# A change to a kernel

A Trainium2 kernel in Tile for eight cores. Each change is traced through the code before it is run; then its result is given, and at the end why.

## The inputs

From the reference program:

~~~python
kernel_name = 'mk_vit_tower_cls_d1_tok_img2048_r4_cd61d4'
~~~

The reference program's inputs, by name, type and shape, before any split over the cores:

~~~text
x: bfloat16 [16, 256, 64, 2]
cls_tok: bfloat16 [1, 1, 512]
L0_tok_log_dt: bfloat16 [256]
L0_tok_B_ri: bfloat16 [256, 64, 2]
L0_tok_inv_A_real: bfloat16 [256, 64]
L0_tok_A_imag: bfloat16 [256, 64]
L0_attn_gamma: bfloat16 [512]
L0_attn_beta: bfloat16 [512]
L0_attn_W_in: bfloat16 [512, 384]
L0_attn_b_in: bfloat16 [384]
L0_attn_W_out: bfloat16 [128, 512]
L0_attn_b_out: bfloat16 [512]
L0_attn_W_skip: bfloat16 [512, 512]
L0_attn_b_skip: bfloat16 [512]
L0_ffn_gate_w: bfloat16 [512, 8]
L0_ffn_w_gate: bfloat16 [8, 512, 352]
L0_ffn_w_up: bfloat16 [8, 512, 352]
L0_ffn_w_down: bfloat16 [8, 352, 512]
L0_ffn_sw_gate: bfloat16 [512, 704]
L0_ffn_sw_up: bfloat16 [512, 704]
L0_ffn_sw_down: bfloat16 [704, 512]
~~~

## The kernel

This version passes the check below. Parts that the changes do not touch are left out, as marked.

~~~python
from concourse import mybir, bass
from concourse.masks import make_identity
F32 = mybir.dt.float32
BF16 = mybir.dt.bfloat16
U32 = mybir.dt.uint32
I32 = mybir.dt.int32
ALU = mybir.AluOpType
ACTF = mybir.ActivationFunctionType
AX = mybir.AxisListType
_R = ("core_a", "core_b", "hbm")
def input_shard_spec():
    return {
        "x": (None, _R, None, None),
        "L0_tok_log_dt": (_R,),
        "L0_tok_B_ri": (_R, None, None),
        "L0_tok_inv_A_real": (_R, None),
        "L0_tok_A_imag": (_R, None),
    }
def kernel(tc, ins, outs):
    nc = tc.nc
    V, S, G, T = nc.vector, nc.scalar, nc.gpsimd, nc.tensor
    out = outs[0]
# ... lines 23 to 26 left out
    with es:
        cp = es.enter_context(tc.sbuf_pool(name="const", bufs=1))
        wk = es.enter_context(tc.sbuf_pool(name="work", bufs=2))
        pgu = es.enter_context(tc.psum_pool(name="pgu", bufs=4))
        py_ = es.enter_context(tc.psum_pool(name="py", bufs=2))
        pm = es.enter_context(tc.psum_pool(name="pm", bufs=2))
# ... lines 33 to 36 left out
        def ps(shape, dt=F32):
            return pm.tile(shape, dt, name="pm", tag="pm")
        def acc(shape, dt=F32):
            return pgu.tile(shape, dt, name="pgu", tag="pgu")
        def psy(shape, dt=F32):
            return py_.tile(shape, dt, name="py", tag="py")
        par = tp.tile([16, 4, 2, 64], BF16, name="par")
        br = tp.tile([16, 2, 64, 2], BF16, name="br")
        ldt = tp.tile([16, 2], BF16, name="ldt")
        nc.sync.dma_start(out=par[:, 0], in_=ins["L0_tok_inv_A_real"].rearrange("(a g) n -> g a n", a=2))
        with nc.allow_non_contiguous_dma(reason="64 bytes"):
            nc.scalar.dma_start(out=ldt[:], in_=ins["L0_tok_log_dt"].rearrange("(a g) -> g a", a=2))
        nc.sync.dma_start(out=par[:, 1], in_=ins["L0_tok_A_imag"].rearrange("(a g) n -> g a n", a=2))
        nc.scalar.dma_start(out=br[:], in_=ins["L0_tok_B_ri"].rearrange("(a g) n r -> g a n r", a=2))
        xt = tp.tile([128, 4, 128], BF16, name="xt")
        nc.sync.dma_start(out=xt[:], in_=ins["x"].rearrange("c h n r -> (c h) (n r)").rearrange("(i p) f -> p i f", p=128))
        vec = cp.tile([23, 128], BF16, name="vec")
        vrows = [("L0_attn_gamma", 0, 4), ("L0_attn_beta", 4, 8), ("L0_attn_b_in", 8, 11), ("L0_attn_b_out", 15, 19), ("L0_attn_b_skip", 19, 23)]
        for name, r0, r1 in vrows:
            nc.scalar.dma_start(out=vec[r0:r1, :], in_=ins[name].rearrange("(k p) -> k p", p=128))
        nc.scalar.dma_start(out=vec[11:15, :], in_=ins["cls_tok"].rearrange("a b (k p) -> (a b k) p", p=128))
        b12 = cp.tile([2, 512], BF16, name="b12")
        nc.scalar.dma_start(out=b12[0:1], in_=ins["L0_attn_b_out"][:].unsqueeze(0))
        nc.scalar.dma_start(out=b12[1:2], in_=ins["L0_attn_b_skip"][:].unsqueeze(0))
        ident = cp.tile([128, 128], BF16, name="ident")
        make_identity(nc, ident[:])
        mhalf = cp.tile([128, 8], F32, name="mhalf")
        G.memset(mhalf[:], -0.5)
        junk = cp.tile([128, 1], F32, name="junk")
        S.activation(junk[:], mhalf[:, 0:1], ACTF.Exp)
        win = ap.tile([128, 4, 384], BF16, name="win")
        nc.sync.dma_start(out=win[:], in_=ins["L0_attn_W_in"].rearrange("(k p) s -> p k s", p=128))
        wskip = ap.tile([128, 4, 512], BF16, name="wskip")
        nc.sync.dma_start(out=wskip[:], in_=ins["L0_attn_W_skip"].rearrange("(k p) s -> p k s", p=128))
        wout = ap.tile([128, 512], BF16, name="wout")
        nc.sync.dma_start(out=wout[:], in_=ins["L0_attn_W_out"][:, :])
        gw = cp.tile([128, 4, 8], BF16, name="gw")
        nc.sync.dma_start(out=gw[:], in_=ins["L0_ffn_gate_w"].rearrange("(k p) s -> p k s", p=128))
        cwg = ap.tile([128, 4, 352], BF16, name="cwg")
        cwu = ap.tile([128, 4, 352], BF16, name="cwu")
        cwd = ap.tile([128, 3, 512], BF16, name="cwd")
        csg = ap.tile([128, 4, 88], BF16, name="csg")
        csu = ap.tile([128, 4, 88], BF16, name="csu")
        csd = ap.tile([88, 512], BF16, name="csd")
# ... lines 81 to 89 left out
        swg = cp.tile([128, 4, 704], BF16, name="swg")
        nc.sync.dma_start(out=swg[:], in_=ins["L0_ffn_sw_gate"].rearrange("(k p) s -> p k s", p=128))
        swu = cp.tile([128, 4, 704], BF16, name="swu")
        nc.sync.dma_start(out=swu[:], in_=ins["L0_ffn_sw_up"].rearrange("(k p) s -> p k s", p=128))
        wg = cp.tile([128, 8, 4, 352], BF16, name="wg")
        wu = cp.tile([128, 8, 4, 352], BF16, name="wu")
        wd = cp.tile([128, 8, 3, 512], BF16, name="wd")
        swd = cp.tile([128, 6, 512], BF16, name="swd")
# ... lines 98 to 109 left out
        ldtb = tp.tile([16, 2, 64], BF16, name="ldtb")
        S.copy(ldtb[:], ldt[:].unsqueeze(2).to_broadcast([16, 2, 64]))
        T.transpose(pP[:, 4], ldtb[:].rearrange("g a n -> g (a n)"), ident[0:16, 0:16])
        for k in range(2, 4):
            T.transpose(pP[:, k], par[:, k].rearrange("g a n -> g (a n)"), ident[0:16, 0:16])
        sm = tp.tile([128, 24, 16], F32, name="sm")
        AR, DT, AI, BR, BI, ZR, ZI, U1, ZI2, U2, DEN, Q, GR, GI, A1, A2, B1, B2, ZQ = range(19)
        f = lambda k: sm[:, k]
        S.activation(f(DT), pP[:, 4], ACTF.Exp)
        S.activation(f(AR), pP[:, 0], ACTF.Exp)
        V.tensor_copy(f(AI), pP[:, 1])
        S.copy(sm[:, BR:BI + 1], pP[:, 2:4])
        S.activation(junk[:], mhalf[:, 0:1], ACTF.Silu)
        V.scalar_tensor_tensor(f(ZR), f(AR), -0.5, f(DT), ALU.mult, ALU.mult)
        V.scalar_tensor_tensor(f(ZI), f(AI), 0.5, f(DT), ALU.mult, ALU.mult)
        V.tensor_scalar(f(U1), f(ZR), -1.0, 1.0, ALU.mult, ALU.add)
# ... lines 126 to 132 left out
        va = tp.tile([128, 2, 17, 16], F32, name="va")
        G.memset(va[:, 0, 0], 1.0)
        G.memset(va[:, 1, 0], 0.0)
        V.tensor_mul(va[:, 0, 1], f(ZQ), f(DEN))
        V.scalar_tensor_tensor(va[:, 1, 1], f(ZI), 2.0, f(DEN), ALU.mult, ALU.mult)
        def cmul(eng, o, a, b_re, b_im, J, tag):
            t1 = tp.tile([128, 2, J, 16], F32, name="cm1" + tag, tag="cm1" + tag, bufs=2)
            t2 = tp.tile([128, 2, J, 16], F32, name="cm2" + tag, tag="cm2" + tag, bufs=2)
            bb = lambda z: z.unsqueeze(1).unsqueeze(1).to_broadcast([128, 2, J, 16])
            eng.tensor_tensor(t1[:], a, bb(b_re), ALU.mult)
            eng.tensor_tensor(t2[:], a, bb(b_im), ALU.mult)
            eng.tensor_tensor(o[:, 0], t1[:, 0], t2[:, 1], ALU.subtract)
            eng.tensor_tensor(o[:, 1], t1[:, 1], t2[:, 0], ALU.add)
        for k in (1, 2, 4, 8):
            cmul(V, va[:, :, k + 1:2 * k + 1], va[:, :, 1:k + 1], va[:, 0, k], va[:, 1, k], k, "v")
        vab = tp.tile([128, 2, 16, 16], BF16, name="vab")
        S.copy(vab[:], va[:, :, 0:16])
        vb = tp.tile([128, 2, 9, 16], F32, name="vb")
        S.copy(vb[:, :, 0], va[:, :, 0])
        V.tensor_copy(vb[:, :, 1], va[:, :, 16])
        for k in (1, 2, 4):
            cmul(V, vb[:, :, k + 1:2 * k + 1], vb[:, :, 1:k + 1], vb[:, 0, k], vb[:, 1, k], k, "v")
        vbb = tp.tile([128, 2, 8, 16], BF16, name="vbb")
        S.copy(vbb[:], vb[:, :, 0:8])
        G.tensor_tensor(f(Q), f(DT), f(DEN), ALU.mult)
        G.tensor_tensor(f(A1), f(BR), f(U1), ALU.mult)
        G.tensor_tensor(f(A2), f(BI), f(ZI), ALU.mult)
        G.tensor_tensor(f(B1), f(BR), f(ZI), ALU.mult)
        G.tensor_tensor(f(B2), f(BI), f(U1), ALU.mult)
        G.tensor_tensor(f(GR), f(A1), f(A2), ALU.subtract)
        G.tensor_tensor(f(GI), f(B1), f(B2), ALU.add)
        v0 = tp.tile([128, 2, 4, 16], F32, name="v0")
        G.tensor_tensor(f(Q), f(Q), f(Q), ALU.add) if False else G.tensor_scalar(f(Q), f(Q), 2.0, None, ALU.mult)
        G.tensor_tensor(v0[:, 0, 0], f(GR), f(Q), ALU.mult)
        G.tensor_tensor(v0[:, 1, 0], f(GI), f(Q), ALU.mult)
        for k in range(3):
            cmul(G, v0[:, :, k + 1:k + 2], v0[:, :, k:k + 1], vb[:, 0, 8], vb[:, 1, 8], 1, "g")
        v0b = tp.tile([128, 3, 4, 16], BF16, name="v0b")
        S.copy(v0b[:, 0:2], v0[:])
        S.activation(v0b[:, 2], v0[:, 1], ACTF.Copy, scale=-1.0)
        pC = acc([128, 4, 2, 4, 32], BF16)
        for i in range(4):
            for r in range(2):
                src = xt[:, i].rearrange("p (n r) -> p r n", r=2)[:, r]
                for a in range(2):
                    T.transpose(pC[64 * a:64 * a + 64, i, r].rearrange("p c h -> p (c h)"), src, ident[:])
        ct = tp.tile([128, 2, 16, 16], BF16, name="ct")
        for a in range(2):
            for r in range(2):
                S.copy(ct[64 * a:64 * a + 64, r].rearrange("p (i c) g -> p i c g", i=4),
                       pC[64 * a:64 * a + 64, :, r, :, 16 * a:16 * a + 16])
        v1 = [tp.tile([128, 2, 8, 16, 8], BF16, name=f"v1{gh}") for gh in range(2)]
        wc = [tp.tile([128, 4, 2, 16, 8], BF16, name=f"wc{gh}") for gh in range(2)]
        hT = ap.tile([128, 4, 16, 32], BF16, name="hT")
        pks = {}
        fl = lambda z: z.rearrange("p a i g -> p (a i) g")
        def gen_w(gh):
            gs = slice(8 * gh, 8 * gh + 8)
            w1 = tp.tile([128, 4, 2, 16, 8], BF16, name="w1", tag="w1")
            w2 = tp.tile([128, 4, 2, 16, 8], BF16, name="w2", tag="w2")
            cb = fl(ct[:, :, :, gs]).unsqueeze(1).to_broadcast([128, 4, 32, 8])
            vv = lambda q: v0b[:, q, :, gs].unsqueeze(2).to_broadcast([128, 4, 32, 8])
            V.tensor_tensor(w1[:].rearrange("p l a c g -> p l (a c) g"), cb, vv(0), ALU.mult)
            V.tensor_tensor(w2[:].rearrange("p l a c g -> p l (a c) g"), cb, vv(2), ALU.mult)
            V.tensor_tensor(wc[gh][:, :, 0], w1[:, :, 0], w2[:, :, 1], ALU.add)
            V.tensor_tensor(wc[gh][:, :, 1], w2[:, :, 0], w1[:, :, 1], ALU.subtract)
        def gen_v(gh):
            gs = slice(8 * gh, 8 * gh + 8)
            for jh in range(2):
                js = slice(4 * jh, 4 * jh + 4)
                t1 = tp.tile([128, 4, 2, 16, 8], BF16, name="vt1", tag="vt1", bufs=2)
                t2 = tp.tile([128, 4, 2, 16, 8], BF16, name="vt2", tag="vt2", bufs=2)
                va_ = fl(vab[:, :, :, gs]).unsqueeze(1).to_broadcast([128, 4, 32, 8])
                vv = lambda q: vbb[:, q, js, gs].unsqueeze(2).to_broadcast([128, 4, 32, 8])
                V.tensor_tensor(t1[:].rearrange("p l a c g -> p l (a c) g"), va_, vv(0), ALU.mult)
                V.tensor_tensor(t2[:].rearrange("p l a c g -> p l (a c) g"), va_, vv(1), ALU.mult)
                V.tensor_tensor(v1[gh][:, 0, js], t1[:, :, 0], t2[:, :, 1], ALU.subtract)
                V.tensor_tensor(v1[gh][:, 1, js], t1[:, :, 1], t2[:, :, 0], ALU.add)
        def k_mm(gh):
            for a in range(2):
                pk = acc([128, 8, 4, 16])
# ... lines 214 to 231 left out
        vcol = cp.tile([128, 23], F32, name="vcol")
        S.copy(vcol[:], pv[:, 0:23])
        betab = cp.tile([128, 4], BF16, name="betab")
        S.copy(betab[:], pv[:, 4:8])
        pbi = ps([128, 3])
        for j in range(3):
            for k in range(4):
                T.matmul(pbi[:, j:j + 1], lhsT=win[:, k, 128 * j:128 * j + 128], rhs=betab[:, k:k + 1], start=(k == 0), stop=(k == 3))
        binc = cp.tile([128, 3], F32, name="binc")
        S.copy(binc[:], pbi[:])
        G.tensor_tensor(binc[:], binc[:], vcol[:, 8:11], ALU.add)
        hb0 = cp.tile([128, 1], F32, name="hb0")
        G.tensor_scalar(hb0[:], binc[:, 0:1], 0.5, None, ALU.mult)
        wing = win
        for k in range(4):
            G.tensor_scalar(wing[:, k], win[:, k], vcol[:, k:k + 1], None, ALU.mult)
        ones = cp.tile([128, 128], BF16, name="ones")
        G.memset(ones[:], 1.0)
        mean = cp.tile([128, 128], F32, name="mean")
        G.memset(mean[:], 1.0 / 512)
        onef = cp.tile([128, 128], F32, name="onef")
        G.memset(onef[:], 1.0)
        iota8 = cp.tile([128, 8], F32, name="iota8")
        G.iota(iota8[:], [[1, 8]], base=0, channel_multiplier=0, allow_small_or_imprecise_dtypes=True)
        EPS = 1e-5
        def small(shape, dt=F32):
            small.n += 1
            return ap.tile(shape, dt, name=f"cl{small.n}")
        small.n = 0
        def allsum(x, w):
            p = ps([128, 1])
            for k in range(4):
                T.matmul(p[:], lhsT=w[:], rhs=x[:, k:k + 1], start=(k == 0), stop=(k == 3))
            r = small([128, 1])
            S.copy(r[:], p[:])
            return r
        def center(x):
            m = allsum(x, mean)
            d = small([128, 4])
            G.tensor_scalar(d[:], x, m[:, 0:1], None, ALU.subtract)
            d2 = small([128, 4])
            G.tensor_tensor(d2[:], d[:], d[:], ALU.mult)
            return d, allsum(d2, mean)
        clsc = vcol[:, 11:15]
        d, v = center(clsc)
        q = small([128, 2])
        G.tensor_scalar(q[:, 0:1], v[:], 1.0 + EPS, EPS * EPS, ALU.mult, ALU.add)
        G.tensor_scalar(q[:, 1:2], v[:], EPS, None, ALU.add)
        rq = small([128, 2])
        G.tensor_tensor(rq[:], q[:], mhalf[:, 0:2], ALU.pow)
        x2c = small([128, 4], BF16)
        x1c = small([128, 4], BF16)
        G.tensor_scalar(x2c[:], d[:], rq[:, 0:1], None, ALU.mult)
        G.tensor_scalar(x1c[:], d[:], rq[:, 1:2], None, ALU.mult)
        pgc = ps([128, 3])
        for j in range(3):
            for k in range(4):
# ... lines 289 to 305 left out
        for r0 in (11, 15, 19):
# ... lines 307 to 319 left out
        def top2(lg, nt, pool, tag):
            mx = pool.tile([128, nt, 8], F32, name="mx" + tag, tag="mx" + tag)
            ix = pool.tile([128, nt, 8], U32, name="ix" + tag, tag="ix" + tag)
            for j in range(nt):
                V.max(mx[:, j], lg[:, j])
                V.max_index(ix[:, j], mx[:, j], lg[:, j])
            ixf = pool.tile([128, nt, 2], F32, name="ixf" + tag, tag="ixf" + tag)
            V.tensor_copy(ixf[:], ix[:, :, 0:2])
            m12 = pool.tile([128, nt, 2, 8], BF16, name="m12" + tag, tag="m12" + tag)
            V.tensor_tensor(m12[:], iota8[:].unsqueeze(1).unsqueeze(1).to_broadcast([128, nt, 2, 8]), ixf[:].unsqueeze(3).to_broadcast([128, nt, 2, 8]), ALU.is_equal)
            return m12, mx
        def weights(eng, lg, mx, m12, nt, pool, tag, out_):
            dl = pool.tile([128, nt, 9], F32, name="dl" + tag, tag="dl" + tag)
            tt = pool.tile([128, nt, 9], F32, name="tt" + tag, tag="tt" + tag)
            ex = pool.tile([128, nt, 9], F32, name="ex" + tag, tag="ex" + tag)
            sm_ = pool.tile([128, nt], F32, name="sm" + tag, tag="sm" + tag)
            cm = pool.tile([128, nt, 8], F32, name="cm" + tag, tag="cm" + tag)
            eng.tensor_tensor(dl[:, :, 0:8], lg, mx[:, :, 0:1].to_broadcast([128, nt, 8]), ALU.subtract)
            eng.tensor_tensor(dl[:, :, 8], mx[:, :, 1], mx[:, :, 0], ALU.subtract)
            S.activation(tt[:], dl[:], ACTF.Tanh, scale=0.5)
            eng.tensor_scalar(ex[:], tt[:], -1.0, 1.0, ALU.mult, ALU.add)
            V.reciprocal(ex[:], ex[:])
            eng.tensor_scalar(tt[:], tt[:], 1.0, None, ALU.add)
            eng.tensor_tensor(ex[:], tt[:], ex[:], ALU.mult)
            V.tensor_reduce(sm_[:], ex[:, :, 0:8], AX.X, ALU.add)
            V.reciprocal(sm_[:], sm_[:])
            eng.tensor_tensor(cm[:], ex[:, :, 8:9].to_broadcast([128, nt, 8]), m12[:, :, 1], ALU.mult)
            eng.tensor_tensor(cm[:], cm[:], m12[:, :, 0], ALU.add)
            eng.tensor_tensor(out_, cm[:], sm_[:].unsqueeze(2).to_broadcast([128, nt, 8]), ALU.mult)
# ... lines 349 to 353 left out
        CH = (0, 128, 224)
        SCH = (0, 128, 256, 384, 512, 576)
        pc1, pc2 = ps([128, 4]), ps([128, 4])
        for hc in range(4):
# ... lines 358 to 371 left out
        G.tensor_tensor(gcl[0:88, 3:4], sc[0:88, 3:4], uc[0:88, 3:4], ALU.mult)
        pdc = ps([128, 4])
        for o in range(4):
            for hc in range(3):
                T.matmul(pdc[:, o:o + 1], lhsT=cwd[:, hc, 128 * o:128 * o + 128], rhs=gcl[:, hc:hc + 1], start=(hc == 0), stop=False)
            T.matmul(pdc[:, o:o + 1], lhsT=csd[:, 128 * o:128 * o + 128], rhs=gcl[0:88, 3:4], start=False, stop=True)
        mine = [ap.tile([128, 20], F32, name=f"mine{a}") for a in range(2)]
        every = [ap.tile([128, 8, 20], F32, name=f"every{a}") for a in range(2)]
        G.memset(mine[0][:, 16:20], 0.0)
        S.copy(mine[1][:, 16:20], pdc[:])
        stri = cp.tile([128, 128], BF16, name="stri")
        G.affine_select(out=stri[:], in_=ones[:], pattern=[[1, 128]], compare_op=ALU.is_gt, fill=0.0, base=0, channel_multiplier=-1)
        iota = cp.tile([128, 128, 8], BF16, name="iota")
        G.iota(iota[:], [[1, 128], [0, 8]], base=0, channel_multiplier=0, allow_small_or_imprecise_dtypes=True)
        pz = ap.tile([128, 2, 256], F32, name="pz")
        G.memset(pz[:], 0.0)
        cd = [ap.tile([128, 8, 9], F32, name=f"cd{a}") for a in range(2)]
        ce = [ap.tile([128, 8, 9], F32, name=f"ce{a}") for a in range(2)]
        for a in range(2):
            G.memset(cd[a][:, :, 0], 0.0)
            G.tensor_copy(ce[a][:, :, 0], s0[:].to_broadcast([128, 8]))
        G.memset(wd[0:32, :, 2], 0.0)
        G.memset(swd[0:64, 5], 0.0)
        ts.close()
        mp = es.enter_context(tc.sbuf_pool(name='moe', bufs=1))
        x2T = ap.tile([128, 4, 512], BF16, name="x2T")
        xnT = cp.tile([128, 4, 512], BF16, name="xnT")
        xn = mp.tile([128, 4, 512], BF16, name="xn")
        t1s = cp.tile([128, 4, 512], F32, name="t1s")
        skb = ap.tile([128, 4, 512], BF16, name="skb")
        rs2i = cp.tile([128, 4], F32, name="rs2i")
        cols = lambda i: slice(128 * i, 128 * i + 128)
        def pre(tiles):
            i0 = tiles[0]
            st = wk.tile([128, 2, 6], F32, name="st", tag="st")
            mv = wk.tile([128, 2, 2], F32, name="mv", tag="mv")
            q = wk.tile([128, 2, 2], F32, name="q", tag="q")
            rq = wk.tile([128, 2, 2], F32, name="rq", tag="rq")
            nb = wk.tile([128, 2], F32, name="nb", tag="nb")
            ph = psy([128, 2, 512], BF16)
            for j, i in enumerate(tiles):
                for l in range(4):
                    T.transpose(ph[:, j, 128 * l:128 * l + 128], hT[:, l, 4 * i:4 * i + 4].rearrange("p c h -> p (c h)"), ident[:])
            for j in range(2):
                V.bn_stats(st[:, j], ph[:, j])
            for j in range(2):
                V.bn_aggr(mv[:, j], st[:, j])
            V.tensor_scalar(q[:, :, 0], mv[:, :, 1], 1.0 + EPS, EPS * EPS, ALU.mult, ALU.add)
            V.tensor_scalar(q[:, :, 1], mv[:, :, 1], EPS, None, ALU.add)
            G.tensor_tensor(rq[:, :, 0], q[:, :, 0], mhalf[:, 0:2], ALU.pow)
            G.tensor_tensor(rq[:, :, 1], q[:, :, 1], mhalf[:, 0:2], ALU.pow)
            px = ps([128, 4, 256], BF16)
            for j in range(2):
                x2 = wk.tile([128, 512], BF16, name="x2", tag="x2")
                if j == 1:
                    V.tensor_scalar(x2[:], ph[:, j], mv[:, j, 0:1], rq[:, j, 0:1], ALU.subtract, ALU.mult)
                else:
                    V.scalar_tensor_tensor(nb[:, 0:1], mv[:, j, 0:1], -1.0, rq[:, j, 0:1], ALU.mult, ALU.mult)
                    S.activation(x2[:], ph[:, j], ACTF.Identity, bias=nb[:, 0:1], scale=rq[:, j, 0:1])
                for l in range(4):
                    T.transpose(px[:, l, 128 * j:128 * j + 128], x2[:, 128 * l:128 * l + 128], ident[:])
            c0 = 128 * i0
            S.copy(x2T[:, 0:2, c0:c0 + 256], px[:, 0:2])
            V.tensor_copy(x2T[:, 2:4, c0:c0 + 256], px[:, 2:4])
            G.tensor_tensor(rs2i[:, i0:i0 + 2], rq[:, :, 0], rq[:, :, 1], ALU.mult)
            G.tensor_tensor(rs2i[:, i0:i0 + 2], rs2i[:, i0:i0 + 2], q[:, :, 0], ALU.mult)
        dg = ap.tile([128, 512], F32, name="dg")
        ab = ap.tile([128, 512], F32, name="ab")
        th = ap.tile([128, 512], F32, name="th")
        al = ap.tile([128, 512], F32, name="al")
        hl = ap.tile([128, 2, 256], F32, name="hl")
        pr = ap.tile([128, 2, 256], F32, name="pr")
        yT = ap.tile([128, 512], BF16, name="yT")
        def gates(a):
            c0, c1 = 256 * a, 256 * a + 256
            pg = [acc([128, 256]) for _ in range(3)]
            for j in (0, 1, 2):
                for k in range(4):
                    T.matmul(pg[j][:], lhsT=wing[:, k, 128 * j:128 * j + 128], rhs=x2T[:, k, c0:c1], start=(k == 0), stop=(k == 3))
            S.activation(al[:, c0:c1], pg[0][:], ACTF.Tanh, bias=hb0[:], scale=0.5)
            V.tensor_scalar(dg[:, c0:c1], al[:, c0:c1], -0.5, 0.5, ALU.mult, ALU.add)
            V.tensor_scalar(al[:, c0:c1], al[:, c0:c1], 0.5, 0.5, ALU.mult, ALU.add)
            V.scalar_tensor_tensor(ab[:, c0:c1], pg[1][:], binc[:, 1:2], al[:, c0:c1], ALU.add, ALU.mult)
            S.activation(th[:, c0:c1], pg[2][:], ACTF.Tanh, bias=binc[:, 2:3], scale=1.0)
            dga, aba = dg[:, c0:c1], ab[:, c0:c1]
            dv = dga.rearrange("p (c h) -> p c h", h=32)
            cv = lambda z: z[:, a].rearrange("p (c h) -> p c h", h=32)
            V.tensor_copy(cv(pz)[:, :, 0], dv[:, :, 0])
            V.memset(dv[:, :, 0], 0.0)
            V.tensor_tensor_scan(pr[:, a], dga, pz[:, a], 0.0, ALU.mult, ALU.add)
            V.tensor_copy(mine[a][:, 0:8], cv(pr)[:, :, 31])
            V.tensor_tensor_scan(hl[:, a], dga, aba, 0.0, ALU.mult, ALU.add)
            V.tensor_copy(mine[a][:, 8:16], cv(hl)[:, :, 31])
            with tc.collective(replica_groups=[list(range(8))], shared_outs=[every[a][:]], sems=1) as cc:
                (recv,) = cc.sems
                inc = cc.remote_dma_broadcast_einops(every[a][:], mine[a][:], remote_sem=recv, repeat="R p f -> S p R f")
                cc.wait_inc(recv, inc, acquire=[every[a][:]])
        def skip(i):
            psk = psy([128, 512])
            for k in range(4):
                T.matmul(psk[:], lhsT=x2T[:, k, cols(i)], rhs=wskip[:, k], start=(k == 0), stop=(k == 3))
            S.activation(skb[:, i], psk[:], ACTF.Copy, scale=rs2i[:, i:i + 1])
        def carry(a):
            c0 = 256 * a
            cs = ap.tile([128, 8, 9], F32, name=f"cs{a}")
            V.tensor_copy(cd[a][:, :, 1:9], every[a][:, :, 0:8].rearrange("p q c -> p c q"))
            V.tensor_copy(ce[a][:, :, 1:9], every[a][:, :, 8:16].rearrange("p q c -> p c q"))
            fl_ = lambda z: z[:].rearrange("p c q -> p (c q)")
            V.tensor_tensor_scan(fl_(cs), fl_(cd[a]), fl_(ce[a]), 0.0, ALU.mult, ALU.add)
            cin = ap.tile([128, 8], F32, name=f"cin{a}")
            V.tensor_copy(cin[:], cs[:, :, bass.ds(pid_v, 1)].rearrange("p c o -> p (c o)"))
            hs = dg[:, c0:c0 + 256]
            V.tensor_tensor(hs.rearrange("p (c h) -> p c h", h=32), pr[:, a].rearrange("p (c h) -> p c h", h=32), cin[:].unsqueeze(2).to_broadcast([128, 8, 32]), ALU.mult)
            V.tensor_add(hs, hs, hl[:, a])
            V.tensor_mul(yT[:, c0:c0 + 256], hs, th[:, c0:c0 + 256])
        mv2 = cp.tile([128, 4, 2], F32, name="mv2")
        rn = cp.tile([128, 4], F32, name="rn")
        nb2 = cp.tile([128, 4], F32, name="nb2")
        def h1_start(i):
            pA = acc([128, 512])
            T.matmul(pA[:], lhsT=ones[0:2, :], rhs=b12[:], start=True, stop=False)
            for l in range(4):
                T.matmul(pA[:, 128 * l:128 * l + 128], lhsT=hT[:, l, 4 * i:4 * i + 4].rearrange("p c h -> p (c h)"), rhs=ident[:], start=False, stop=False)
            T.matmul(pA[:], lhsT=ident[:], rhs=skb[:, i], start=False, stop=False)
            return pA
        def h1(tiles, pAs):
            i0 = tiles[0]
            st = wk.tile([128, 2, 6], F32, name="st", tag="st")
            for j, i in enumerate(tiles):
                T.matmul(pAs[j][:], lhsT=yT[:, cols(i)], rhs=wout[:], start=False, stop=True)
                V.bn_stats(st[:, j], pAs[j][:])
            for j, i in enumerate(tiles):
                V.bn_aggr(mv2[:, i], st[:, j])
            V.tensor_scalar(rn[:, i0:i0 + 2], mv2[:, i0:i0 + 2, 1], EPS, None, ALU.add)
            G.tensor_tensor(rn[:, i0:i0 + 2], rn[:, i0:i0 + 2], mhalf[:, 0:2], ALU.pow)
            px = ps([128, 4, 256], BF16)
            for j, i in enumerate(tiles):
                if j == 1:
                    V.tensor_scalar(xn[:, i], pAs[j][:], mv2[:, i, 0:1], rn[:, i:i + 1], ALU.subtract, ALU.mult)
                else:
                    V.scalar_tensor_tensor(nb2[:, i:i + 1], mv2[:, i, 0:1], -1.0, rn[:, i:i + 1], ALU.mult, ALU.mult)
                    S.activation(xn[:, i], pAs[j][:], ACTF.Identity, bias=nb2[:, i:i + 1], scale=rn[:, i:i + 1])
                for l in range(4):
                    T.transpose(px[:, l, 128 * j:128 * j + 128], xn[:, i, 128 * l:128 * l + 128], ident[:])
            c0 = 128 * i0
            S.copy(xnT[:, 0:2, c0:c0 + 256], px[:, 0:2])
            V.tensor_copy(xnT[:, 2:4, c0:c0 + 256], px[:, 2:4])
            for j, i in enumerate(tiles):
                S.copy(t1s[:, i], pAs[j][:])
        CAP = 128
        cnt = cp.tile([128, 2, 8], F32, name="cnt")
        drop = cp.tile([128, 4, 8], F32, name="drop")
        sw = cp.tile([128, 2, 8], F32, name="sw")
        Pm = [mp.tile([128, 2, 128, 8], BF16, name=f"Pm{a}") for a in range(2)]
        PT = [mp.tile([128, 8, 2, 128], BF16, name=f"PT{a}") for a in range(2)]
        def router(a):
            lg = cp.tile([128, 2, 8], F32, name=f"lg{a}")
            pl = ps([128, 2, 8])
            for j in range(2):
                for k in range(4):
                    T.matmul(pl[:, j], lhsT=xnT[:, k, cols(2 * a + j)], rhs=gw[:, k], start=(k == 0), stop=(k == 3))
            V.tensor_copy(lg[:], pl[:])
            m12, mx = top2(lg[:], 2, wk, "r")
            mm = wk.tile([128, 2, 8], BF16, name="mm", tag="mm")
            V.tensor_tensor(mm[:], m12[:, :, 0], m12[:, :, 1], ALU.add)
            pp = ps([128, 3, 8])
            T.matmul(pp[:, 0], lhsT=stri[:], rhs=mm[:, 0], start=True, stop=True)
            T.matmul(pp[:, 1], lhsT=ones[:], rhs=mm[:, 0], start=True, stop=False)
            T.matmul(pp[:, 1], lhsT=stri[:], rhs=mm[:, 1], start=False, stop=True)
            T.matmul(pp[:, 2], lhsT=ones[:], rhs=mm[:, 0], start=True, stop=False)
            T.matmul(pp[:, 2], lhsT=ones[:], rhs=mm[:, 1], start=False, stop=True)
            fl_ = lambda z: z.rearrange("p a e -> p (a e)")
            posm = wk.tile([128, 2, 8], F32, name="posm", tag="posm")
            V.scalar_tensor_tensor(posm[:], pp[:, 0:2], 1.0, mm[:], ALU.add, ALU.mult)
            posb = wk.tile([128, 2, 8], BF16, name="posb", tag="posb")
            V.tensor_scalar(posb[:], posm[:], -1.0, None, ALU.add)
            V.tensor_copy(cnt[:, a], pp[:, 2])
            for j in range(2):
                V.tensor_tensor(Pm[a][:, j], iota[:], posb[:, j].unsqueeze(1).to_broadcast([128, 128, 8]), ALU.is_equal)
            cb = wk.tile([128, 2, 8], BF16, name="cb", tag="cb")
            weights(V, lg[:], mx, m12, 2, wk, "r", cb[:])
            V.scalar_tensor_tensor(fl_(drop[:, 2 * a:2 * a + 2]), fl_(posm[:]), CAP + 0.5, fl_(cb[:]), ALU.is_gt, ALU.mult)
            return cb
        def slots(a, cb):
            for j in range(2):
                pt = ps([128, 8, 128], BF16)
                for e in range(8):
                    T.transpose(pt[:, e], Pm[a][:, j, :, e], ident[:])
                eng = S.copy if j == 0 else V.tensor_copy
                eng(PT[a][:, :, j], pt[:])
            pw = ps([128, 8])
            for e in range(8):
                for j in range(2):
                    T.matmul(pw[:, e:e + 1], lhsT=Pm[a][:, j, :, e], rhs=cb[:, j, e:e + 1], start=(j == 0), stop=(j == 1))
            V.tensor_copy(sw[:, a], pw[:])
        pre((0, 1))
        pre((2, 3))
        gates(0)
# ... lines 570 to 574 left out
        h1((0, 1), pA)
        carry(1)
        pB = [h1_start(i) for i in range(2, 4)]
        cbA = router(0)
        h1((2, 3), pB)
        cbB = router(1)
        ctot = ap.tile([128, 4], F32, name="ctot")
        V.tensor_reduce(ctot[:], every[1][:, :, 16:20].rearrange("p q f -> p f q"), AX.X, ALU.add)
        ctb = ap.tile([128, 4], BF16, name="ctb")
        V.tensor_tensor(ctb[:], ctot[:], h1c[:], ALU.add)
        pct = ps([4, 128], BF16)
        T.transpose(pct[:], ctb[:], ident[:])
        orow = cp.tile([4, 128], BF16, name="orow")
        S.copy(orow[:], pct[:])
        nc.sync.dma_start(out=out[:, 0, :].rearrange("c (k p) -> k c p", p=128), in_=orow[:].unsqueeze(1).to_broadcast([4, 16, 128]))
        ats.close()
        lp = es.enter_context(tc.sbuf_pool(name='late', bufs=1, side="right"))
        gsh = mp.tile([128, 6, 512], BF16, name="gsh")
        def shared_gu(a):
            c0, c1 = 256 * a, 256 * a + 256
            for hc in range(6):
                s0_ = SCH[hc]
                p1, p2 = acc([128, 256]), acc([128, 256])
                for k in range(4):
                    T.matmul(p1[:], lhsT=swg[:, k, s0_:s0_ + 128], rhs=xnT[:, k, c0:c1], start=(k == 0), stop=(k == 3))
                for k in range(4):
                    T.matmul(p2[:], lhsT=swu[:, k, s0_:s0_ + 128], rhs=xnT[:, k, c0:c1], start=(k == 0), stop=(k == 3))
                sl = wk.tile([128, 384], BF16, name="sl", tag="sl")
                S.activation(sl[:, 0:256], p1[:], ACTF.Silu)
                V.tensor_tensor(gsh[:, hc, c0:c1], p2[:], sl[:, 0:256], ALU.mult)
        def gate_up(wgf, wuf, x, g):
            p1, p2 = acc([128, 3, 128]), acc([128, 3, 128])
            for p_, wf in ((p1, wgf), (p2, wuf)):
                for hc in range(3):
                    for k in range(4):
                        T.matmul(p_[:, hc], lhsT=wf(k, slice(CH[hc], CH[hc] + 128)), rhs=x(k), start=(k == 0), stop=(k == 3))
            sl = wk.tile([128, 384], BF16, name="sl", tag="sl")
            f3 = lambda z: z[:].rearrange("p a n -> p (a n)")
            S.activation(sl[:], f3(p1), ACTF.Silu)
            V.tensor_tensor(f3(g), f3(p2), sl[:], ALU.mult)
        ye = [mp.tile([128, 8, 512], BF16, name=f"ye{a}") for a in range(2)]
        def gather(a, e):
            pxg = ps([128, 4, 128])
            for k in range(4):
                for j in range(2):
                    T.matmul(pxg[:, k], lhsT=xn[:, 2 * a + j, 128 * k:128 * k + 128], rhs=Pm[a][:, j, :, e], start=(j == 0), stop=(j == 1))
            xgT = wk.tile([128, 4, 128], BF16, name="xgT", tag="xgT")
            S.copy(xgT[:], pxg[:])
            return xgT
        def expert_gu(e, xgT):
            g = wk.tile([128, 3, 128], BF16, name="g", tag="g")
            gate_up(lambda k, c: wg[:, e, k, c], lambda k, c: wu[:, e, k, c], lambda k: xgT[:, k], g)
            return g
        def down(a, e, g):
            pyy = psy([128, 512])
            for hc in range(3):
                T.matmul(pyy[:], lhsT=g[:, hc], rhs=wd[:, e, hc], start=(hc == 0), stop=(hc == 2))
            V.tensor_scalar(ye[a][:, e], pyy[:], sw[:, a, e:e + 1], None, ALU.mult)
        ob = lp.tile([128, 4, 512], BF16, name="ob")
        rcv = [lp.tile([128, 8, 512], BF16, name=f"rcv{i}") for i in range(4)]
        def finish(i):
            a = i // 2
            po = psy([128, 512])
            for hc in range(6):
                T.matmul(po[:], lhsT=gsh[:, hc, cols(i)], rhs=swd[:, hc], start=(hc == 0), stop=False)
            for e in range(8):
                T.matmul(po[:], lhsT=PT[a][:, e, i % 2], rhs=ye[a][:, e], start=False, stop=(e == 7))
            V.tensor_tensor(ob[:, i], po[:], t1s[:, i], ALU.add)
            with tc.collective(replica_groups=[list(range(8))], shared_outs=[rcv[i][:]], sems=1) as cc:
                (recv,) = cc.sems
                inc = cc.remote_dma_broadcast_einops(rcv[i][:], ob[:, i], remote_sem=recv, repeat="R p f -> S p R f")
                cc.wait_inc(recv, inc, acquire=[rcv[i][:]])
            for c in range(4):
                nc.sync.dma_start(out=out[4 * i + c, 1:257, :].rearrange("(r h) d -> h r d", h=32), in_=rcv[i][32 * c:32 * c + 32])
        shared_gu(0)
        ovf = mp.tile([1, 2], F32, name="ovf")
        V.tensor_reduce(ovf[:, 0:1], cnt[0:1].rearrange("p a e -> p (a e)"), AX.X, ALU.max)
        ovi = mp.tile([1, 2], I32, name="ovi")
        V.tensor_copy(ovi[:, 0:1], ovf[:, 0:1])
        nmax = nc.values_load(ovi[0:1, 0:1], min_val=0, max_val=256)
        with tc.If(nmax > CAP, preferred_fallthrough_block=False):
            with tc.For_i(0, 8) as e:
                dcol = wk.tile([128, 4], F32, name="dcol", tag="dcol")
                V.tensor_copy(dcol[:], drop[:, :, bass.ds(e, 1)].rearrange("p i o -> p (i o)"))
                for i in range(4):
                    g = wk.tile([128, 3, 128], BF16, name="g", tag="g")
                    ew = lambda w: (lambda k, c: w[:, bass.ds(e, 1), k, c].rearrange("p o c -> p (o c)"))
                    gate_up(ew(wg), ew(wu), lambda k: xnT[:, k, cols(i)], g)
                    pyy = psy([128, 512])
                    for hc in range(3):
                        T.matmul(pyy[:], lhsT=g[:, hc], rhs=wd[:, bass.ds(e, 1), hc].rearrange("p o c -> p (o c)"), start=(hc == 0), stop=(hc == 2))
                    V.scalar_tensor_tensor(t1s[:, i], pyy[:], dcol[:, i:i + 1], t1s[:, i], ALU.mult, ALU.add)
        seq = [(a, e) for a in range(2) for e in range(8)]
        xg = {q: gather(*q) for q in seq[0:2]}
        slots(0, cbA)
        slots(1, cbB)
        gq = {}
        for n, q in enumerate(seq):
            gq[q] = expert_gu(q[1], xg.pop(q))
            if n + 2 < 16:
                xg[seq[n + 2]] = gather(*seq[n + 2])
            if n >= 1:
                p = seq[n - 1]
                down(p[0], p[1], gq.pop(p))
            if n == 9:
                finish(0)
            if n == 11:
                finish(1)
        down(1, 7, gq.pop((1, 7)))
        shared_gu(1)
        finish(2)
        finish(3)
~~~

## The check

Each version is built for the chip and then run in the instruction-level simulator with its race detector on. The run must end, and the outputs must be finite and agree with the reference within bounds. A version can fail by a data race, a semaphore race, a deadlock, NaN or inf, wrong values, a read of memory that it has not written, or a refusal by the build. The simulator fills memory that was never written with NaN and refuses most reads of bytes that still belong to an earlier tile. Tile gives a tile its slot at its first write; tiles of one tag take their slots in the order in which the code first writes them, while other ready work may be reordered; a deadlock over slots is found when the kernel is built.

## Change 1, to the kernel above

~~~diff
--- before.py
+++ after.py
@@ -53,11 +53,11 @@
         vec = cp.tile([23, 128], BF16, name="vec")
         vrows = [("L0_attn_gamma", 0, 4), ("L0_attn_beta", 4, 8), ("L0_attn_b_in", 8, 11), ("L0_attn_b_out", 15, 19), ("L0_attn_b_skip", 19, 23)]
         for name, r0, r1 in vrows:
-            nc.scalar.dma_start(out=vec[r0:r1, :], in_=ins[name].rearrange("(k p) -> k p", p=128))
-        nc.scalar.dma_start(out=vec[11:15, :], in_=ins["cls_tok"].rearrange("a b (k p) -> (a b k) p", p=128))
+            nc.sync.dma_start(out=vec[r0:r1, :], in_=ins[name].rearrange("(k p) -> k p", p=128))
+        nc.sync.dma_start(out=vec[11:15, :], in_=ins["cls_tok"].rearrange("a b (k p) -> (a b k) p", p=128))
         b12 = cp.tile([2, 512], BF16, name="b12")
-        nc.scalar.dma_start(out=b12[0:1], in_=ins["L0_attn_b_out"][:].unsqueeze(0))
-        nc.scalar.dma_start(out=b12[1:2], in_=ins["L0_attn_b_skip"][:].unsqueeze(0))
+        nc.sync.dma_start(out=b12[0:1], in_=ins["L0_attn_b_out"][:].unsqueeze(0))
+        nc.sync.dma_start(out=b12[1:2], in_=ins["L0_attn_b_skip"][:].unsqueeze(0))
         ident = cp.tile([128, 128], BF16, name="ident")
         make_identity(nc, ident[:])
         mhalf = cp.tile([128, 8], F32, name="mhalf")
@@ -119,7 +119,7 @@
         S.activation(f(AR), pP[:, 0], ACTF.Exp)
         V.tensor_copy(f(AI), pP[:, 1])
         S.copy(sm[:, BR:BI + 1], pP[:, 2:4])
-        S.activation(junk[:], mhalf[:, 0:1], ACTF.Silu)
+        S.activation(junk[:], f(AR)[:, 0:1], ACTF.Silu)
         V.scalar_tensor_tensor(f(ZR), f(AR), -0.5, f(DT), ALU.mult, ALU.mult)
         V.scalar_tensor_tensor(f(ZI), f(AI), 0.5, f(DT), ALU.mult, ALU.mult)
         V.tensor_scalar(f(U1), f(ZR), -1.0, 1.0, ALU.mult, ALU.add)
@@ -146,14 +146,14 @@
         for k in (1, 2, 4, 8):
             cmul(V, va[:, :, k + 1:2 * k + 1], va[:, :, 1:k + 1], va[:, 0, k], va[:, 1, k], k, "v")
         vab = tp.tile([128, 2, 16, 16], BF16, name="vab")
-        S.copy(vab[:], va[:, :, 0:16])
+        V.tensor_copy(vab[:], va[:, :, 0:16])
         vb = tp.tile([128, 2, 9, 16], F32, name="vb")
-        S.copy(vb[:, :, 0], va[:, :, 0])
+        G.tensor_copy(vb[:, :, 0], va[:, :, 0])
         V.tensor_copy(vb[:, :, 1], va[:, :, 16])
         for k in (1, 2, 4):
             cmul(V, vb[:, :, k + 1:2 * k + 1], vb[:, :, 1:k + 1], vb[:, 0, k], vb[:, 1, k], k, "v")
         vbb = tp.tile([128, 2, 8, 16], BF16, name="vbb")
-        S.copy(vbb[:], vb[:, :, 0:8])
+        V.tensor_copy(vbb[:], vb[:, :, 0:8])
         G.tensor_tensor(f(Q), f(DT), f(DEN), ALU.mult)
         G.tensor_tensor(f(A1), f(BR), f(U1), ALU.mult)
         G.tensor_tensor(f(A2), f(BI), f(ZI), ALU.mult)
@@ -162,14 +162,14 @@
         G.tensor_tensor(f(GR), f(A1), f(A2), ALU.subtract)
         G.tensor_tensor(f(GI), f(B1), f(B2), ALU.add)
         v0 = tp.tile([128, 2, 4, 16], F32, name="v0")
-        G.tensor_tensor(f(Q), f(Q), f(Q), ALU.add) if False else G.tensor_scalar(f(Q), f(Q), 2.0, None, ALU.mult)
+        G.tensor_scalar(f(Q), f(Q), 2.0, None, ALU.mult)
         G.tensor_tensor(v0[:, 0, 0], f(GR), f(Q), ALU.mult)
         G.tensor_tensor(v0[:, 1, 0], f(GI), f(Q), ALU.mult)
         for k in range(3):
             cmul(G, v0[:, :, k + 1:k + 2], v0[:, :, k:k + 1], vb[:, 0, 8], vb[:, 1, 8], 1, "g")
         v0b = tp.tile([128, 3, 4, 16], BF16, name="v0b")
-        S.copy(v0b[:, 0:2], v0[:])
-        S.activation(v0b[:, 2], v0[:, 1], ACTF.Copy, scale=-1.0)
+        G.tensor_copy(v0b[:, 0:2], v0[:])
+        G.tensor_scalar(v0b[:, 2], v0[:, 1], -1.0, None, ALU.mult)
         pC = acc([128, 4, 2, 4, 32], BF16)
         for i in range(4):
             for r in range(2):
@@ -244,7 +244,7 @@
         G.tensor_scalar(hb0[:], binc[:, 0:1], 0.5, None, ALU.mult)
         wing = win
         for k in range(4):
-            G.tensor_scalar(wing[:, k], win[:, k], vcol[:, k:k + 1], None, ALU.mult)
+            S.activation(wing[:, k], win[:, k], ACTF.Copy, scale=vcol[:, k:k + 1])
         ones = cp.tile([128, 128], BF16, name="ones")
         G.memset(ones[:], 1.0)
         mean = cp.tile([128, 128], F32, name="mean")
@@ -260,8 +260,9 @@
         small.n = 0
         def allsum(x, w):
             p = ps([128, 1])
-            for k in range(4):
-                T.matmul(p[:], lhsT=w[:], rhs=x[:, k:k + 1], start=(k == 0), stop=(k == 3))
+            j4, t = small([128, 4]), small([128, 1])
+            S.activation(j4[:], x, ACTF.Copy, accum_out=t[:])
+            T.matmul(p[:], lhsT=w[:], rhs=t[:], start=True, stop=True)
             r = small([128, 1])
             S.copy(r[:], p[:])
             return r
@@ -271,7 +272,7 @@
             G.tensor_scalar(d[:], x, m[:, 0:1], None, ALU.subtract)
             d2 = small([128, 4])
             G.tensor_tensor(d2[:], d[:], d[:], ALU.mult)
-            return d, allsum(d2, mean)
+            return d, allsum(d2[:], mean)
         clsc = vcol[:, 11:15]
         d, v = center(clsc)
         q = small([128, 2])
@@ -383,6 +384,10 @@
         G.affine_select(out=stri[:], in_=ones[:], pattern=[[1, 128]], compare_op=ALU.is_gt, fill=0.0, base=0, channel_multiplier=-1)
         iota = cp.tile([128, 128, 8], BF16, name="iota")
         G.iota(iota[:], [[1, 128], [0, 8]], base=0, channel_multiplier=0, allow_small_or_imprecise_dtypes=True)
+        eoff = cp.tile([128, 8], F32, name="eoff")
+        G.iota(eoff[:], [[128, 8]], base=-1, channel_multiplier=0, allow_small_or_imprecise_dtypes=True)
+        tokid = cp.tile([128, 2], F32, name="tokid")
+        G.iota(tokid[:], [[128, 2]], base=0, channel_multiplier=1, allow_small_or_imprecise_dtypes=True)
         pz = ap.tile([128, 2, 256], F32, name="pz")
         G.memset(pz[:], 0.0)
         cd = [ap.tile([128, 8, 9], F32, name=f"cd{a}") for a in range(2)]
@@ -390,8 +395,8 @@
         for a in range(2):
             G.memset(cd[a][:, :, 0], 0.0)
             G.tensor_copy(ce[a][:, :, 0], s0[:].to_broadcast([128, 8]))
-        G.memset(wd[0:32, :, 2], 0.0)
-        G.memset(swd[0:64, 5], 0.0)
+        V.memset(wd[0:32, :, 2], 0.0)
+        V.memset(swd[0:64, 5], 0.0)
         ts.close()
         mp = es.enter_context(tc.sbuf_pool(name='moe', bufs=1))
         x2T = ap.tile([128, 4, 512], BF16, name="x2T")
@@ -517,13 +522,18 @@
             S.copy(xnT[:, 0:2, c0:c0 + 256], px[:, 0:2])
             V.tensor_copy(xnT[:, 2:4, c0:c0 + 256], px[:, 2:4])
             for j, i in enumerate(tiles):
+                nc.sync.dma_start(out=xd[i // 2][128 * j:128 * j + 128, :], in_=xn[:, i])
+            for j, i in enumerate(tiles):
                 S.copy(t1s[:, i], pAs[j][:])
         CAP = 128
         cnt = cp.tile([128, 2, 8], F32, name="cnt")
         drop = cp.tile([128, 4, 8], F32, name="drop")
         sw = cp.tile([128, 2, 8], F32, name="sw")
         Pm = [mp.tile([128, 2, 128, 8], BF16, name=f"Pm{a}") for a in range(2)]
-        PT = [mp.tile([128, 8, 2, 128], BF16, name=f"PT{a}") for a in range(2)]
+        idx = [cp.tile([128, 8], U32, name=f"idx{a}") for a in range(2)]
+        cix = [cp.tile([128, 2, 2], U32, name=f"cix{a}") for a in range(2)]
+        xd = [tc.dram_tile([256, 512], BF16, name=f"xd{a}") for a in range(2)]
+        yd = [tc.dram_tile([1024, 512], BF16, name=f"yd{a}") for a in range(2)]
         def router(a):
             lg = cp.tile([128, 2, 8], F32, name=f"lg{a}")
             pl = ps([128, 2, 8])
@@ -551,19 +561,25 @@
             cb = wk.tile([128, 2, 8], BF16, name="cb", tag="cb")
             weights(V, lg[:], mx, m12, 2, wk, "r", cb[:])
             V.scalar_tensor_tensor(fl_(drop[:, 2 * a:2 * a + 2]), fl_(posm[:]), CAP + 0.5, fl_(cb[:]), ALU.is_gt, ALU.mult)
-            return cb
-        def slots(a, cb):
-            for j in range(2):
-                pt = ps([128, 8, 128], BF16)
-                for e in range(8):
-                    T.transpose(pt[:, e], Pm[a][:, j, :, e], ident[:])
-                eng = S.copy if j == 0 else V.tensor_copy
-                eng(PT[a][:, :, j], pt[:])
-            pw = ps([128, 8])
+            tw = wk.tile([128, 2, 8, 2], BF16, name="tw", tag="tw")
+            V.tensor_copy(tw[:, :, :, 0], cb[:])
+            G.tensor_copy(tw[:, :, :, 1], tokid[:].unsqueeze(2).to_broadcast([128, 2, 8]))
+            pw = ps([128, 8, 2])
             for e in range(8):
                 for j in range(2):
-                    T.matmul(pw[:, e:e + 1], lhsT=Pm[a][:, j, :, e], rhs=cb[:, j, e:e + 1], start=(j == 0), stop=(j == 1))
-            V.tensor_copy(sw[:, a], pw[:])
+                    T.matmul(pw[:, e], lhsT=Pm[a][:, j, :, e], rhs=tw[:, j, e], start=(j == 0), stop=(j == 1))
+            V.tensor_copy(idx[a][:], pw[:, :, 1])
+            V.tensor_copy(sw[:, a], pw[:, :, 0])
+            px = wk.tile([128, 2, 8], F32, name="px8", tag="px8")
+            pq = wk.tile([128, 2, 8], F32, name="pq8", tag="pq8")
+            G.tensor_scalar(px[:], posm[:], CAP + 0.5, 4096.0, ALU.is_gt, ALU.mult)
+            G.tensor_tensor(pq[:], posm[:], eoff[:].unsqueeze(1).to_broadcast([128, 2, 8]), ALU.add)
+            G.tensor_tensor(px[:], px[:], pq[:], ALU.add)
+            pr4 = wk.tile([128, 2, 2, 8], F32, name="pr4", tag="pr4")
+            G.tensor_tensor(pr4[:], m12[:], px[:].unsqueeze(2).to_broadcast([128, 2, 2, 8]), ALU.mult)
+            cf = wk.tile([128, 2, 2], F32, name="cf", tag="cf")
+            V.tensor_reduce(cf[:], pr4[:], AX.X, ALU.add)
+            V.tensor_copy(cix[a][:], cf[:])
         pre((0, 1))
         pre((2, 3))
         gates(0)
@@ -575,9 +591,9 @@
         h1((0, 1), pA)
         carry(1)
         pB = [h1_start(i) for i in range(2, 4)]
-        cbA = router(0)
+        router(0)
         h1((2, 3), pB)
-        cbB = router(1)
+        router(1)
         ctot = ap.tile([128, 4], F32, name="ctot")
         V.tensor_reduce(ctot[:], every[1][:, :, 16:20].rearrange("p q f -> p f q"), AX.X, ALU.add)
         ctb = ap.tile([128, 4], BF16, name="ctb")
@@ -612,12 +628,14 @@
             f3 = lambda z: z[:].rearrange("p a n -> p (a n)")
             S.activation(sl[:], f3(p1), ACTF.Silu)
             V.tensor_tensor(f3(g), f3(p2), sl[:], ALU.mult)
-        ye = [mp.tile([128, 8, 512], BF16, name=f"ye{a}") for a in range(2)]
-        def gather(a, e):
-            pxg = ps([128, 4, 128])
+        def fetch(a, e):
+            xr = mp.tile([128, 512], BF16, name="xr", tag="xr", bufs=4)
+            G.indirect_dma_start(out=xr[:], out_offset=None, in_=xd[a][:, :], in_offset=bass.IndirectOffsetOnAxis(ap=idx[a][:, e:e + 1], axis=0))
+            return xr
+        def gather(a, e, xr):
+            pxg = ps([128, 4, 128], BF16)
             for k in range(4):
-                for j in range(2):
-                    T.matmul(pxg[:, k], lhsT=xn[:, 2 * a + j, 128 * k:128 * k + 128], rhs=Pm[a][:, j, :, e], start=(j == 0), stop=(j == 1))
+                T.transpose(pxg[:, k], xr[:, 128 * k:128 * k + 128], ident[:])
             xgT = wk.tile([128, 4, 128], BF16, name="xgT", tag="xgT")
             S.copy(xgT[:], pxg[:])
             return xgT
@@ -629,16 +647,26 @@
             pyy = psy([128, 512])
             for hc in range(3):
                 T.matmul(pyy[:], lhsT=g[:, hc], rhs=wd[:, e, hc], start=(hc == 0), stop=(hc == 2))
-            V.tensor_scalar(ye[a][:, e], pyy[:], sw[:, a, e:e + 1], None, ALU.mult)
+            ye = mp.tile([128, 512], BF16, name="ye", tag="ye", bufs=3)
+            V.tensor_scalar(ye[:], pyy[:], sw[:, a, e:e + 1], None, ALU.mult)
+            nc.sync.dma_start(out=yd[a][128 * e:128 * e + 128, :], in_=ye[:])
         ob = lp.tile([128, 4, 512], BF16, name="ob")
         rcv = [lp.tile([128, 8, 512], BF16, name=f"rcv{i}") for i in range(4)]
+        yr = [mp.tile([128, 2, 512], BF16, name=f"yr{i}") for i in range(4)]
+        for i in range(4):
+            G.memset(yr[i][:], 0.0)
+        def collect(i):
+            a, j = i // 2, i % 2
+            for k in range(2):
+                G.indirect_dma_start(out=yr[i][:, k], out_offset=None, in_=yd[a][:, :],
+                                     in_offset=bass.IndirectOffsetOnAxis(ap=cix[a][:, j, k:k + 1], axis=0),
+                                     bounds_check=1023, oob_is_err=False)
         def finish(i):
-            a = i // 2
             po = psy([128, 512])
             for hc in range(6):
                 T.matmul(po[:], lhsT=gsh[:, hc, cols(i)], rhs=swd[:, hc], start=(hc == 0), stop=False)
-            for e in range(8):
-                T.matmul(po[:], lhsT=PT[a][:, e, i % 2], rhs=ye[a][:, e], start=False, stop=(e == 7))
+            for k in range(2):
+                T.matmul(po[:], lhsT=ident[:], rhs=yr[i][:, k], start=False, stop=(k == 1))
             V.tensor_tensor(ob[:, i], po[:], t1s[:, i], ALU.add)
             with tc.collective(replica_groups=[list(range(8))], shared_outs=[rcv[i][:]], sems=1) as cc:
                 (recv,) = cc.sems
@@ -647,40 +675,47 @@
             for c in range(4):
                 nc.sync.dma_start(out=out[4 * i + c, 1:257, :].rearrange("(r h) d -> h r d", h=32), in_=rcv[i][32 * c:32 * c + 32])
         shared_gu(0)
-        ovf = mp.tile([1, 2], F32, name="ovf")
-        V.tensor_reduce(ovf[:, 0:1], cnt[0:1].rearrange("p a e -> p (a e)"), AX.X, ALU.max)
-        ovi = mp.tile([1, 2], I32, name="ovi")
-        V.tensor_copy(ovi[:, 0:1], ovf[:, 0:1])
-        nmax = nc.values_load(ovi[0:1, 0:1], min_val=0, max_val=256)
-        with tc.If(nmax > CAP, preferred_fallthrough_block=False):
-            with tc.For_i(0, 8) as e:
-                dcol = wk.tile([128, 4], F32, name="dcol", tag="dcol")
-                V.tensor_copy(dcol[:], drop[:, :, bass.ds(e, 1)].rearrange("p i o -> p (i o)"))
-                for i in range(4):
-                    g = wk.tile([128, 3, 128], BF16, name="g", tag="g")
-                    ew = lambda w: (lambda k, c: w[:, bass.ds(e, 1), k, c].rearrange("p o c -> p (o c)"))
-                    gate_up(ew(wg), ew(wu), lambda k: xnT[:, k, cols(i)], g)
-                    pyy = psy([128, 512])
-                    for hc in range(3):
-                        T.matmul(pyy[:], lhsT=g[:, hc], rhs=wd[:, bass.ds(e, 1), hc].rearrange("p o c -> p (o c)"), start=(hc == 0), stop=(hc == 2))
-                    V.scalar_tensor_tensor(t1s[:, i], pyy[:], dcol[:, i:i + 1], t1s[:, i], ALU.mult, ALU.add)
         seq = [(a, e) for a in range(2) for e in range(8)]
-        xg = {q: gather(*q) for q in seq[0:2]}
-        slots(0, cbA)
-        slots(1, cbB)
+        xr = {q: fetch(*q) for q in seq[0:4]}
+        xg = {q: gather(*q, xr.pop(q)) for q in seq[0:2]}
         gq = {}
         for n, q in enumerate(seq):
+            if n == 8:
+                ovf = mp.tile([1, 2], F32, name="ovf")
+                V.tensor_reduce(ovf[:, 0:1], cnt[0:1].rearrange("p a e -> p (a e)"), AX.X, ALU.max)
+                ovi = mp.tile([1, 2], I32, name="ovi")
+                V.tensor_copy(ovi[:, 0:1], ovf[:, 0:1])
+                nmax = nc.values_load(ovi[0:1, 0:1], min_val=0, max_val=256)
+                with tc.If(nmax > CAP, preferred_fallthrough_block=False):
+                    with tc.For_i(0, 8) as e:
+                        dcol = wk.tile([128, 4], F32, name="dcol", tag="dcol")
+                        V.tensor_copy(dcol[:], drop[:, :, bass.ds(e, 1)].rearrange("p i o -> p (i o)"))
+                        for i in range(4):
+                            g = mp.tile([128, 3, 128], BF16, name="gi", tag="gi", bufs=1)
+                            ew = lambda w: (lambda k, c: w[:, bass.ds(e, 1), k, c].rearrange("p o c -> p (o c)"))
+                            gate_up(ew(wg), ew(wu), lambda k: xnT[:, k, cols(i)], g)
+                            pyy = psy([128, 512])
+                            for hc in range(3):
+                                T.matmul(pyy[:], lhsT=g[:, hc], rhs=wd[:, bass.ds(e, 1), hc].rearrange("p o c -> p (o c)"), start=(hc == 0), stop=(hc == 2))
+                            V.scalar_tensor_tensor(t1s[:, i], pyy[:], dcol[:, i:i + 1], t1s[:, i], ALU.mult, ALU.add)
             gq[q] = expert_gu(q[1], xg.pop(q))
+            if n + 4 < 16:
+                xr[seq[n + 4]] = fetch(*seq[n + 4])
             if n + 2 < 16:
-                xg[seq[n + 2]] = gather(*seq[n + 2])
+                xg[seq[n + 2]] = gather(*seq[n + 2], xr.pop(seq[n + 2]))
             if n >= 1:
                 p = seq[n - 1]
                 down(p[0], p[1], gq.pop(p))
-            if n == 9:
+            if n == 8:
+                collect(0)
+                collect(1)
+            if n == 11:
                 finish(0)
-            if n == 11:
+            if n == 12:
                 finish(1)
         down(1, 7, gq.pop((1, 7)))
+        collect(2)
+        collect(3)
         shared_gu(1)
         finish(2)
         finish(3)
~~~

### Trace

1. The hunks in order.
   - `vec`, `cls_tok` and `b12` loads move from `nc.scalar` to `nc.sync`.
   - The `junk` Silu reads `f(AR)[:, 0:1]`.
   - `vab`, `vbb`, `vb[:, :, 0]` and `v0b` are produced on V or G instead of S, and the dead `if False` goes.
   - `wing` is scaled on S.
   - `allsum` sums on S through `accum_out`, then runs one matmul. `center` passes `d2[:]`.
   - New constants are `eoff` and `tokid`. Two memsets move to V.
   - `h1` stores `xn` to `xd`. `PT` goes; `idx`, `cix`, `xd`, `yd` arrive.
   - `router` absorbs `slots` and computes `idx`, `sw`, `cix`.
   - `fetch` (tag `xr`, 4 slots) feeds `gather`, which now transposes. `down` writes `ye` (3 slots) to `yd`. `collect` fills `yr`. `finish` adds `yr`.
   - The `If` moves to n == 8 with tag `gi`. `finish(0)` and `finish(1)` move to n = 11 and n = 12.

2. Early moves. The sync loads fill rows 0:4, 4:8, 8:11, 11:15, 15:19 and 19:23 of `vec`, so all 23 rows are still written. `f(AR)` is written by `S.activation(f(AR), pP[:, 0], ACTF.Exp)` before the Silu. The G operations touch `va`, `vb`, `v0`, `v0b`, all SBUF; the Trainium skill's PSUM page bars GpSimd from PSUM only. `vb[:, :, 0]` is complete before `vbb` reads 0:8.

3. `S.activation(wing[:, k], win[:, k], ACTF.Copy, scale=vcol[:, k:k + 1])` works in place, as the G version did. The `pbi` matmuls read the unscaled `win` earlier in program order, so the tracked write-after-read keeps `binc` right. A per-partition scale on Copy has the same form as the one in `skip`.

4. `allsum`: can the changed operand be a tile rather than a view? The printed calls give `vcol[:, 11:15]` and `d2[:]`, both views. `t` [128,1] is the sum of four fp32 columns, and mean.T @ t gives total/512 on each partition, the same sum regrouped. `mean` and `t` are both F32. `j4` has shape [128,4], matching x. Calls inside the omitted lines cannot be judged.

5. `xd` is named in `h1` before its assignment in the text, but `h1` is first called after the list exists. Tiles 0 and 1 write rows 0:128 and 128:256 of `xd[0]`; tiles 2 and 3 do the same for `xd[1]`. All 256 rows exist before a fetch, and each half has its own tile.

6. `idx` arithmetic. `tokid` is p + 128j, at most 255, exact in BF16. `Pm[a][:, j, :, e]` has at most one 1 per slot, since positions are distinct counts within the expert over both j. `pw[:, e]` is [128,2]: column 0 the weight, column 1 the token number. The eight groups share one bank, but each is j = 0 with start then j = 1, closed before the next begins. A later start clears bits and not data, as the Trainium skill's PSUM page says, so finished columns stay. An empty slot gives index 0 and weight 0: a legal row, finite, multiplied by exactly zero in `down`.

7. `cix` arithmetic. For a chosen expert e at position p, `posm` = p + 1 and `eoff` = 128e − 1, so `pq` = 128e + p. First: e = 0, p = 0 gives 0. Middle: e = 3, p = 17 gives 401. Last: e = 7, p = 127 gives 1023. At p = 128, `posm` = 129 > 128.5 adds 4096, far above 1023. An unchosen expert's value, such as −1, is multiplied by zero in `m12`. The reduction over the last axis of [128,2,2,8] gives [128,2,2], the shape of `cix`. Nothing negative reaches U32.

8. Do skipped rows in `collect` leave unwritten data? `G.memset(yr[i][:], 0.0)` covers both k planes before the gathers, and `bounds_check=1023, oob_is_err=False` skips the dropped rows. `drop` still carries their weights into `t1s` through the `If`, so nothing is counted twice.

9. Ordering on `yd`. At n = 8, `down` handles seq[7] = (0,7), and only then `collect(0)` and `collect(1)` are written. By then rows 0:1024 of `yd[0]` have all eight stores in program order, and the gathers name `yd[a][:, :]` whole, so the tracked dependency covers every store. `collect(2)` and `collect(3)` follow `down(1, 7, ...)`. The Trainium skill's DMA page says two DMAs are ordered by the completion semaphore and not by the queue; the tracked dependency supplies that wait for `xd` and `yd`.

10. Slots for `xr`: four fetches occupy 0–3, and gathers 0 and 1 release two. At n = 0, fetch 4 takes slot 0, then gather 2 runs. At n = 7, fetch 11 takes slot 3 after gather 7 (run at n = 5) freed it. At n = 11, fetch 15 is last. `ye` has three slots, each freed by its store to `yd`, which waits on nothing later. No cycle appears.

11. PSUM in `gather`: `pxg` is [128,4,128] BF16, 1 KiB, one bank. Source and `ident` are BF16, and unit-step even runs meet the transpose rule on the Trainium skill's PSUM page. `xr` is [slot, feature], so the result is [feature, slot], the layout the old one-hot matmul gave.

12. The moved `If`. At n = 8, `gq[seq[7]]` still holds a `g` slot and xg 8 and 9 hold both `xgT` slots. The block uses tag `gi`, so it does not contend with the live `g`. `p1`, `p2` and `pyy` rotate in `pgu` and `py`, whose earlier tiles have readers already issued: `down(0, 6)` was written at n = 7. `sl` is released by the multiply in `expert_gu`. `t1s` is changed before `finish(0)` at n = 11, so the correction is included.

13. `finish` at n = 11 and 12 needs `gsh` columns 0:512; `shared_gu(0)` supplies 0:256 for i = 0 and 1, and `shared_gu(1)` precedes `finish(2)`. `po` starts at hc = 0 and stops at k = 1, with `ident` and `yr` both BF16. Every core runs the collectives in the same order.

14. Space in `mp`: removed are `PT` 8192 and `ye` 16384 bytes per partition; added are `xr` 4096, `ye` 3072, `yr` 8192 and `gi` 768. The pool shrinks by 8448 bytes; additions in `cp` and `wk` are a few hundred bytes.

15. Weighing: every traced place closed. The riskiest new access is the gather from `yd` through `cix`, closed by the whole-tile view `yd[a][:, :]` after all eight stores together with the zeroed `yr`. Remaining doubt lies in hidden callers of `allsum` and in the build's handling of the indirect gathers. The forecast is a pass.

Verdict before the run: it passes the check (chance of passing: 75 in 100).

### Result

The version passed the check.

## Why change 1 passed

A near version deadlocked:

~~~text
concourse.bass_interp.DeadlockException: Deadlock detected!
Tile g_1746 (needed by I-1731, BassTileConditionalBlock from kernel.py::689) is waiting for a slot of tag 'g' (without tag= or offset=, a tile's tag is its name) of pool 'work' (bufs=2); only 1 of that tag's slots is held (by g_1665), but this control-flow block can't start until as many are free as its body uses.
Tile xgT_1925 (needed by I-1926, InstTensorCopy from kernel.py::640) is waiting for a slot of tag 'xgT' (without tag= or offset=, a tile's tag is its name) of pool 'work' (bufs=2); all of that tag's slots are held by xgT_1656, xgT_1704.
[cut]
~~~

From that version to this one:

~~~diff
--- before.py
+++ after.py
@@ -692,5 +692,5 @@
                         V.tensor_copy(dcol[:], drop[:, :, bass.ds(e, 1)].rearrange("p i o -> p (i o)"))
                         for i in range(4):
-                            g = wk.tile([128, 3, 128], BF16, name="g", tag="g")
+                            g = mp.tile([128, 3, 128], BF16, name="gi", tag="gi", bufs=1)
                             ew = lambda w: (lambda k, c: w[:, bass.ds(e, 1), k, c].rearrange("p o c -> p (o c)"))
                             gate_up(ew(wg), ew(wu), lambda k: xnT[:, k, cols(i)], g)
~~~

The riskiest place is the `If` moved inside the loop at n == 8. It is written before `down(p[0], p[1], gq.pop(p))` for seq[7], so one `g` tile is still held when the block must start.

The rule comes from the near version's message: a control-flow block "can't start until as many are free as its body uses". There the body used `wk.tile([128, 3, 128], BF16, name="g", tag="g")` four times over a tag with bufs=2. "only 1 of that tag's slots is held (by g_1665)", likely seq[7]'s tile, and its reader `down` stood after the block. Block and reader waited on each other. The `xgT` line likely follows: xg 8 and 9 hold both slots, and seq[8]'s `expert_gu`, which frees one, also stands after the block.

`mp.tile([128, 3, 128], BF16, name="gi", tag="gi", bufs=1)` gives the body a tag nothing outside holds. Its other tags can drain: `dcol` is used only there, and `sl`, `pgu` and `py` tiles of earlier passes have their readers written before the block. In the kernel before the change the `If` stood ahead of `seq`, with no `g` tile pending, so the shared tag did no harm.

The trace in hindsight. The forecast was right. Step 12 decided it: it saw that seq[7] "still holds a `g` slot" and that tag `gi` avoids it, though it did not state the rule that the near version's message gives. Step 13 is false where it says `finish` at n = 11 and 12 "needs `gsh` columns 0:512": `cols(0)` and `cols(1)` read 0:128 and 128:256, so 0:256, which `shared_gu(0)` writes. The space count of step 14 stands: 24576 removed, 16128 added, 8448 saved. Step 4 left callers of `allsum` in omitted lines open, and step 15 doubted the build's handling of the indirect gathers; the pass settles both for the check, not for a chip.

To carry over. When a conditional block moves into a software-pipelined loop, list each tag its body allocates and check that no tile of that tag is held at that point by a reader written after the block.
